# A change to a kernel

A Trainium2 kernel in raw Bass. Each change is traced through the code before it is run; then its result is given, and at the end why.

## The inputs

From the reference program:

~~~python
kernel_name = 'mk_gnn_ffn_d1_gnn_r32_8a2679'
~~~

The reference program's inputs, by name, type and shape:

~~~text
x: float32 [3125, 256]
src: int32 [53125]
dst: int32 [53125]
L0_gnn_W: float32 [256, 256]
L0_ffn_router_w: float32 [8, 256]
L0_ffn_w1: float32 [8, 256, 256]
L0_ffn_b1: float32 [8, 256]
L0_ffn_w2: float32 [8, 256, 256]
L0_ffn_b2: float32 [8, 256]
~~~

## The kernel

This version passes the check below. Parts that the changes do not touch are left out, as marked.

~~~python
import concourse.bass as bass
from concourse import mybir
from contextlib import ExitStack
F32 = mybir.dt.float32
F16 = mybir.dt.float16
I32 = mybir.dt.int32
U32 = mybir.dt.uint32
ALU = mybir.AluOpType
ACT = mybir.ActivationFunctionType
AXX = mybir.AxisListType.X
P = 128
def gnn_moe(nc, x, src, dst, W, router_w, w1, b1, w2, b2, out):
    N, D = x.shape
    E = src.shape[0]
    NE = router_w.shape[0]
    KD = D // P
    NT = -(-N // P)
    NP = NT * P
# ... lines 19 to 33 left out
    BT = 5
    NB = NT // BT
# ... lines 36 to 47 left out
    with ctx:
        def sb(name, shape, dt):
            return ctx.enter_context(nc.sbuf_tensor(name, shape, dt))
        def sem(name):
            return ctx.enter_context(nc.semaphore(name))
        X = sb("X", [P, NT, D], F32)
        identf = sb("identf", [P, P], F32)
# ... lines 55 to 61 left out
        emax = sb("emax", [P, 2, 2 * NE], F32)
        etop = sb("etop", [2 * NE, 4], F32)
        eexp = sb("eexp", [2 * NE, 2], I32)
        epow = sb("epow", [2 * NE, 4], I32)
        ediag = sb("ediag", [2 * NE, 4, 2 * NE], F32)
        bmax = sb("bmax", [2 * NE, 2], F32)
# ... lines 68 to 70 left out
        wpow = sb("wpow", [1, 2], I32)
        deg = sb("deg", [P, NT], F32)
        stats = sb("stats", [P, NT, 6], F32)
        mean = sb("mean", [P, NT], F32)
        rstd = sb("rstd", [P, NT], F32)
        lt1 = sb("lt1", [P, NT], F32)
# ... lines 77 to 82 stand in the diff
        ARENA = 57600
        arena = sb("arena", [P, ARENA], F16)
# ... lines 85 to 87 left out
        H = arena[:, o:o + 2 * NT * D].rearrange("p (s t d) -> p s t d", s=2, t=NT)
# ... lines 89 to 95 left out
        YR = 6
        HB = 3
        GT = 8
        REG = NP + P
        ROW = 2 * D + 8
        MT = (2 * N - NE) // P + NE
        assert MT % GT == 0 and MT // GT <= 7
        NGR = MT // GT
        MUL = BT * NE
        taken = [0]
        def half(cols):
            taken[0] += cols
            return arena[:, taken[0] - cols:taken[0]]
        wparts = half(NE * 2 * 2 * KD * D).rearrange("p (e o s w) -> p e o s w", e=NE, o=2, s=2)
        rows16 = half(2 * BT * ROW).rearrange("p (c q w) -> p c q w", c=2, q=BT)
        xn2 = half(2 * BT * D * 2).bitcast(F32).rearrange("p (t d) -> p t d", d=D)
        yplanes = arena[:, 0:2 * NT * 2 * D].bitcast(F32).rearrange("p (t k d) -> p t k d", k=2, d=D)
# ... lines 113 to 115 left out
        ysb = half(YR * 2 * D).bitcast(F32).rearrange("p (u d) -> p u d", d=D)
# ... lines 117 to 120 left out
        def lay(base, first, end):
            at = [first]
# ... lines 123 to 158 left out
        wf = second[:, 0:2 * NE * 2 * KD * D].bitcast(F32).rearrange("p (e o w) -> p e o w", e=NE, o=2)
# ... lines 160 to 164 left out
        keywI = late(P, [NG], I32)
# ... lines 166 to 168 left out
        tail = lay(arena, 2 * P * NCH, 2 * ARENA)
        rowm = tail(1, [NCH], F32)
# ... lines 171 to 177 stand in the diff
        rev8 = moe(P, [BT, NE], F32)
        eoff = moe(P, [BT, NE], F32)
        elist = moe(P, [MT, NE], F32)
        tok2 = moe(P, [NT], I32)
        jtab = moe(P, [MT], F32)
# ... lines 183 to 185 left out
        logits = moe(P, [BT, NE], F32)
        probs = moe(P, [BT, NE], F32)
# ... lines 188 to 194 stand in the diff
        carry = moe(P, [NE], F32)
# ... lines 196 to 218 stand in the diff
        ydown = moe(P, [NE], F32)
        padrow = sb("padrow", [1, TAB - EP], F32)
# ... lines 221 to 236 left out
        ones = sb("ones", [2 * NE, P], F32)
        zerosh = sb("zerosh", [P, P], F16)
        rwT = sb("rwT", [P, KD, NE], F32)
# ... lines 240 to 242 left out
        bank = [ctx.enter_context(nc.psum_tensor(f"bank{i}", [P, 512], F32)) for i in range(8)]
        xs = nc.dram_tensor("dispatched_rows", [NE * REG + P, ROW // 2], I32, kind="Internal").ap()
        ybuf = nc.dram_tensor("expert_rows", [2 * NP, D], F32, kind="Internal").ap()
        edge_table = nc.dram_tensor("edge_table", [TAB, 1], F32, kind="Internal").ap()
# ... lines 247 to 250 left out
        s_b2 = sem("output_biases_loaded")
        s_const = sem("constants_ready")
        s_v = sem("vector_chain")
# ... lines 254 to 301 left out
        s_disp = [sem("even_chunks_dispatched"), sem("odd_chunks_dispatched")]
        s_xt = [sem(f"tile_rows_loaded_{u}") for u in range(XR)]
        s_inf = [sem(f"tile_notes_loaded_{g}") for g in range(NGR)]
        s_ret = [sem(f"expert_rows_returned_{u}") for u in range(YR)]
        s_tabs = sem("expert_tables_ready")
        s_n2 = sem("second_normalised_rows_ready")
        s_tr2 = sem("second_row_transposes_in_psum")
        s_xT2 = sem("second_row_transposes_copied")
        s_lg = sem("logits_in_psum")
        s_ex = sem("shifted_logits_ready")
        s_exd = sem("exponentials_ready")
# ... lines 313 to 322 stand in the diff
        s_emax = sem("largest_expert_weights_ready")
        s_erow = sem("largest_expert_weights_in_psum")
        s_epow = sem("powers_of_two_ready")
        s_espread = sem("powers_of_two_in_psum")
        s_es = sem("powers_of_two_copied")
        s_whi = sem("first_weight_parts_ready")
        s_wlo = sem("second_weight_parts_ready")
        s_ct = sem("expert_counts_in_psum")
        s_list = sem("tile_list_ready")
        s_tail = sem("row_ends_known")
        s_zero = sem("row_ends_cleared")
# ... lines 334 to 339 left out
        s_yd = sem("expert_outputs_scaled")
        s_idx2 = sem("return_rows_known")
        s_planes = [sem(f"expert_rows_loaded_{c}") for c in range(NB)]
        s_fin = sem("outputs_ready")
# ... lines 344 to 355 left out
        AFTER_SET = {1: 0, 3: 1, 5: 2, 7: 3}
        XUP = float(1 << 11)
# ... lines 358 to 368 stand in the diff
            AHEAD = 2
            for q in range(AHEAD):
                rows(0, q)
            with eng.Fori(0, NT // 5 - 1) as i:
# ... lines 373 to 376 left out
            for q in range(5):
                if q + AHEAD < 5:
                    rows(NT // 5 - 1, q + AHEAD)
                features(NT // 5 - 1, q)
        def chunk_at(t):
# ... lines 382 to 387 stand in the diff
            rest = E - whole * EQ * P
            sp.wait_ge(s_pad, 3)
# ... lines 390 to 402 left out
            sp.dma_start(X[0:cut, FULL, :], x[FULL * P:FULL * P + cut, :]).then_inc(s_x, 16)
            sp.dma_start(X[cut:TAIL, FULL, :], x[FULL * P + cut:N, :]).then_inc(s_x, 16)
# ... lines 405 to 419 left out
            def load_expert(e):
                for o, dram in enumerate((w1, w2)):
                    sp.dma_start(wf[:, bass.ds(e, 1), o, :].rearrange("p a (k c) -> p (a k) c", k=KD),
                                 dram[bass.ds(e, 1), :, :].rearrange("a (k p) c -> p (a k) c", p=P)).then_inc(s_ew, 16)
            load_expert(0)
# ... lines 425 to 441 stand in the diff
            def load_rows(j, row):
                u = j % XR
                if j >= XR:
# ... lines 445 to 456 stand in the diff
                sp.wait_ge(s_ret[u], 16 * len(range(u, MT, YR)))
            sp.wait_ge(s_y, MT)
            planes = ybuf.rearrange("(t p k) d -> p t k d", p=P, k=2)
            for c in range(NB):
                sp.dma_start(yplanes[:, c * BT:(c + 1) * BT, :, :], planes[:, c * BT:(c + 1) * BT, :, :]).then_inc(s_planes[c], 16)
            for c in range(NB):
                sp.wait_ge(s_fin, (c + 1) * BT)
                n = BT if c < NB - 1 else BT - 1
                t = c * BT
                sp.dma_start(out[t * P:(t + n) * P, :].rearrange("(t p) c -> p t c", p=P),
                             X[:, t:t + n, :]).then_inc(s_out, 16)
            sp.dma_start(out[FULL * P:FULL * P + cut, :], X[0:cut, FULL, :]).then_inc(s_out, 16)
            sp.dma_start(out[FULL * P + cut:N, :], X[cut:TAIL, FULL, :]).then_inc(s_out, 16)
            sp.wait_ge(s_out, 16 * (NB + 2))
        @block.gpsimd
        def _(pool):
# ... lines 473 to 476 left out
            pool.memset(X[:, FULL, :], 0.0).then_inc(s_pad, 1)
# ... lines 478 to 503 left out
            rows = edge_table.rearrange("(a b) o -> a (b o)", b=P)
# ... lines 505 to 509 left out
            for h in range(NH):
                n = min(P, NG - h * P)
                pool.indirect_dma_start(grow[0:n, h, :], None, rows,
                                        bass.IndirectOffsetOnAxis(cgI[0:n, h:h + 1], 0)).then_inc(s_grow, 16)
            def gather_windows():
                for h in range(NH):
                    n = min(P, NG - h * P)
                    pool.indirect_dma_start(wrows[0:n, h, :], None, edge_table,
                                            bass.IndirectOffsetOnAxis(startI[0:n, h:h + 1], 0)).then_inc(s_wg, 16)
# ... lines 519 to 537 left out
            def table(ins):
                k[0] += 1
                ins.then_inc(s_tabs, 1)
            def count_up(tile, pattern, mult, base=0):
                table(pool.iota(tile, pattern=pattern, base=base, channel_multiplier=mult,
                                allow_small_or_imprecise_dtypes=True))
            count_up(rev8[:], [[0, BT], [-1, NE]], 0, NE)
            count_up(eoff[:], [[0, BT], [REG, NE]], 0)
            count_up(tok2[:], [[2 * P, NT]], 2)
            table(pool.memset(trif[:], 1.0))
# ... lines 548 to 554 stand in the diff
            table(pool.affine_select(out=tri[:], in_=trif[:], compare_op=ALU.is_gt, fill=0.0, base=0,
                                     pattern=[[1, P]], channel_multiplier=-1))
            count_up(jtab[:], [[1, MT]], 0)
            count_up(elist[:], [[0, MT], [1, NE]], 0)
            assert k[0] == TABS
            for c in range(NB):
                pool.wait_ge(s_xhi, (c + 1) * BT)
                pool.wait_ge(s_xlo, (c + 1) * BT)
                pool.wait_ge(s_pos, c + 1)
                for q in range(BT):
                    for w in range(2):
                        t = c * BT + q
                        pool.indirect_dma_start(xs, bass.IndirectOffsetOnAxis(posI[:, t, w:w + 1], 0),
                                                rows16[:, c % 2, q, :].bitcast(I32), None, bounds_check=NE * REG - 1,
                                                oob_is_err=False).then_inc(s_disp[c % 2], 16)
            for j in range(MT):
                if j % GT == 0:
                    pool.wait_ge(s_idx2, j // GT + 1)
                pool.wait_ge(s_yd, j + 1)
# ... lines 574 to 579 stand in the diff
            act.sem_inc(s_at[0], 16)
            act.sem_inc(s_at[1], 16)
# ... lines 582 to 584 left out
            act.activation(WT[:], bank[5][:, :].rearrange("p (k n) -> p k n", k=KD), ACT.Copy).then_inc(s_wTc, 1)
            act.activation(rwT[:], bank[6][:, 0:KD * NE].rearrange("p (k n) -> p k n", k=KD), ACT.Copy).then_inc(s_wTc, 1)
            act.activation(b1T[:], bank[6][:, 64:64 + KD * NE].rearrange("p (k n) -> p k n", k=KD),
                           ACT.Copy).then_inc(s_wTc, 1)
            act.wait_ge(s_x, 16 * (FULL // 6 + 2))
            for t in range(NT):
                act.wait_ge(s_sum, t + 1)
                act.activation(xn[:, t % 5, :], X[:, t, :], ACT.Copy, accum_out=lt1[:, t:t + 1]).then_inc(s_sum, 1)
            act.wait_ge(s_sum, NT + 5)
            act.activation(lt3[:], lt1[:], ACT.Copy, scale=-1.0 / D).then_inc(s_sum, 1)
# ... lines 595 to 600 left out
            act.activation(lt1[:], lt2[:], ACT.Copy, scale=1.0 / D, bias=EPS).then_inc(s_var, 1)
# ... lines 602 to 604 left out
            act.activation(deg[:], bank[7][:, 0:NT], ACT.Sqrt, bias=1.0).then_inc(s_sqrt, 1)
            def copy_rows(i, q):
                act.wait_ge(s_tr, i * 5 + (q + 1 + HR))
                act.activation(xT[:, q, :, :], row_slot(q).rearrange("p (k n) -> p k n", k=KD),
                               ACT.Copy).then_inc(s_xT, 1)
            def copy_features(i, q):
# ... lines 611 to 617 left out
                act.activation(hself[:, q, :], feat_slot(q), ACT.Copy, scale=rs2[:, bass.ds(t, 1)]).then_inc(s_hself, 1)
            act.wait_ge(s_rs, 1)
            feature_loop(act, copy_rows, copy_features)
            def copy_counts(r, t):
                act.wait_ge(s_at[t % 2], r * (16 * PER[t % 2]) + transposed(t))
                for g in range(SPT):
                    act.wait_ge(s_cnt, r * NS + (t * SPT + g + 1 + CF))
                    act.activation(CNT[:, t % 2, :].rearrange("p (a d) -> p a d", a=NT)[:, :, g * SD:(g + 1) * SD],
                                   bank[g % CB][:, 0:NT * SD].rearrange("p (a d) -> p a d", a=NT),
                                   ACT.Copy).then_inc(s_cc, 1)
# ... lines 628 to 633 left out
            act.activation(lt2[:], lt1[:], ACT.Sqrt).then_inc(s_std, 1)
            def copy_chunk(c):
# ... lines 636 to 644 stand in the diff
                for q in range(BT):
                    t = c * BT + q
                    act.activation(rows16[:, c % 2, q, 0:D], xn2[:, t % (2 * BT), :], ACT.Copy,
                                   scale=XUP).then_inc(s_xhi, 1)
# ... lines 649 to 669 stand in the diff
                if j >= 2:
                    act.wait_ge(s_hlo, j - 1)
                for f in range(KD):
                    act.activation(hidf[:, j % 2, f * P:(f + 1) * P], bank[j % HB][:, f * P:(f + 1) * P], ACT.Gelu,
                                   bias=b1t[:, f, j:j + 1], scale=tab[:, 0, j:j + 1]).then_inc(s_gelu, 1)
                act.wait_ge(s_gelu, 2 * j + 2)
                if j >= HB:
# ... lines 677 to 682 stand in the diff
            dve.sem_inc(s_aa, AF)
            count = [0]
            def link(ins):
                count[0] += 1
                ins.then_inc(s_v, 1)
                dve.wait_ge(s_v, count[0])
# ... lines 689 to 691 left out
            dve.scalar_tensor_tensor(eval_[:], fdst[:], float(NP), fsrc[:], ALU.mult, ALU.add).then_inc(s_val, 1)
            dve.wait_ge(s_val, 1)
            dve.tensor_reduce(chmax[:], eval_[:].rearrange("p (q e) -> p q e", q=EQ), AXX, ALU.max).then_inc(s_val, 1)
# ... lines 695 to 710 left out
            dve.tensor_reduce(wmax[:, 0:1], Wsb.rearrange("p h c -> p (h c)"), AXX, ALU.max).then_inc(s_wmax, 1)
            dve.tensor_reduce(wmax[:, 1:2], Wsb.rearrange("p h c -> p (h c)"), AXX, ALU.min).then_inc(s_wmax, 1)
# ... lines 713 to 735 left out
            with dve.Fori(0, P // 32) as i:
                for u in range(32):
                    j = i * 32 + u
                    dve.tensor_scalar(lowhot[:, bass.ds(j, 1), :].rearrange("p o c -> p (o c)"), lowh[:],
                                      iotaf[:, bass.ds(j, 1)], None, ALU.is_equal).then_inc(s_hots, 1)
# ... lines 741 to 748 left out
            dve.scalar_tensor_tensor(start[:], cg[:], float(P), ng[:], ALU.mult, ALU.add).then_inc(s_start, 1)
# ... lines 750 to 784 left out
            def normalise(base, i, q):
# ... lines 786 to 788 left out
                dve.tensor_scalar(xn[:, q, :], xt, mean[:, bass.ds(t, 1)], rstd[:, bass.ds(t, 1)],
                                  ALU.subtract, ALU.mult).then_inc(s_xn, 1)
            def split_features(i, q):
# ... lines 792 to 794 left out
                dve.scalar_tensor_tensor(part[:, 1, :], feat_slot(q), rsup[:, bass.ds(t, 1)], part[:, 0, :],
                                         ALU.mult, ALU.subtract).then_inc(s_hc, 1)
# ... lines 797 to 815 left out
            with dve.Fori(0, R) as r:
# ... lines 817 to 867 left out
                for t in range(NT, NT + SHIFT):
# ... lines 869 to 871 left out
                    if ab == NB - 1:
                        dve.wait_ge(s_aa, r * AGR + (ab * NT + (c + 1) * BT + AF))
                        for q in range(BT):
                            dve.bn_stats(stats[:, c * BT + q, :], X[:, c * BT + q, :]).then_inc(s_stat, 1)
# ... lines 876 to 878 left out
            wide8 = lambda a: a.unsqueeze(2).to_broadcast([P, BT, NE])
            def normalise_chunk(c):
# ... lines 881 to 892 stand in the diff
            def second_rows(c):
                for q in range(BT):
                    t = c * BT + q
                    dve.wait_ge(s_xhi, t + 1)
                    dve.scalar_tensor_tensor(rows16[:, c % 2, q, D:2 * D], xn2[:, t % (2 * BT), :], XUP,
                                             rows16[:, c % 2, q, 0:D], ALU.mult, ALU.subtract).then_inc(s_xlo, 1)
            def pick(c):
                note = rows16[:, c % 2, :, 2 * D:ROW].bitcast(F32)
# ... lines 901 to 914 left out
                link(dve.tensor_reduce(m12[:, 2, :], eq[:], AXX, ALU.max))
                link(dve.tensor_tensor(hot2[:], rev8[:], wide8(m12[:, 2, :]), ALU.is_equal))
                link(dve.tensor_tensor(picked[:], hot1[:], hot2[:], ALU.add))
                if c == NB - 1:
                    link(dve.tensor_scalar(picked[:, BT - 1, :], picked[:, BT - 1, :], live[:], None, ALU.mult))
                dve.tensor_copy(hots16[:], picked[:]).then_inc(s_hs, 1)
# ... lines 921 to 933 stand in the diff
            def place(c):
                dve.wait_ge(s_rk, c + 1)
                rk = bank[6][:, c * MUL:(c + 1) * MUL].rearrange("p (q e) -> p q e", e=NE)
                link(dve.tensor_tensor(ranks[:], rk, eoff[:], ALU.add))
                if c == NB - 1:
                    link(dve.tensor_scalar(ranks[:, BT - 1, :], ranks[:, BT - 1, :], dead[:], None, ALU.add))
                dve.tensor_tensor(eq[:], ranks[:], hot1[:], ALU.mult)
                link(dve.tensor_tensor(ranks[:], ranks[:], hot2[:], ALU.mult))
# ... lines 942 to 969 stand in the diff
            link(dve.tensor_tensor(tiles[0:1, :], n[0:1, :], eoff[0:1, 0, :], ALU.add))
            dve.tensor_copy(tailI[:], tiles[0:1, :]).then_inc(s_tail, 1)
            dve.wait_ge(s_tail, 1)
            link(dve.tensor_scalar(tiles, n, float(P - 1), None, ALU.add))
            link(dve.tensor_copy(countsI[:], tiles))
# ... lines 975 to 979 left out
            gd, hu, ej, first, cnt, yd = (tab[:, i, :] for i in range(6))
# ... lines 981 to 990 left out
            dve.tensor_copy(rowI[:], first[0:1, :]).then_inc(s_list, 1)
            dve.wait_ge(s_list, 1)
            def select(out, val):
                link(dve.tensor_tensor(tsel2[:], tsel[:], per_tile(val), ALU.mult))
                link(dve.tensor_reduce(out, tsel2[:], AXX, ALU.add))
            link(dve.tensor_tensor(tsel[:], elist[:], per_expert(ej), ALU.is_equal))
            select(first, n)
# ... lines 998 to 1020 stand in the diff
            select(yd, ydown[:])
# ... lines 1022 to 1033 stand in the diff
                link(dve.tensor_tensor(samef[:, at], infos[:, at, 1], ej[:, at], ALU.is_equal))
# ... lines 1035 to 1044 stand in the diff
                                         hid[:, j % HB, 0, :], ALU.mult, ALU.subtract).then_inc(s_hlo, 1)
            def scale_rows(j):
# ... lines 1047 to 1054 stand in the diff
                    if j % GT == 0:
                        read_notes(j // GT)
                if j >= LAG:
                    scale_rows(j - LAG)
            for c in range(NB):
# ... lines 1060 to 1067 stand in the diff
            pe.sem_inc(s_cnt, CF)
            pe.sem_inc(s_ag, 1)
            pe.sem_inc(s_tr, HR)
# ... lines 1071 to 1079 left out
            mm(bank[1][:, 0:NCH], ones[0:1, :], rowp[:], start=True, stop=True).then_inc(s_mb, 1)
# ... lines 1081 to 1093 left out
            mm(bank[4][:, 0:2], ones[0:1, :], wpow[:].bitcast(F32), start=True, stop=True).then_inc(s_wb, 1)
# ... lines 1095 to 1104 left out
            mm(bank[7][:, 0:NT], zerosh[:], zerosh[:, 0:NT], start=False, stop=True).then_inc(s_deg, 1)
# ... lines 1106 to 1110 left out
            def rows(i, q):
# ... lines 1112 to 1172 left out
            pe.wait_ge(s_tabs, TABS)
            def turn_rows(c):
                for q in range(BT):
                    t = c * BT + q
                    pe.wait_ge(s_n2, t + 1)
# ... lines 1178 to 1195 stand in the diff
                for d in range(1, BT):
# ... lines 1197 to 1240 stand in the diff
                for f in range(KD):
                    for k in range(KD):
                        for a, (sw, sx) in enumerate(PARTS):
                            last = mm(bank[j % HB][:, f * P:(f + 1) * P],
                                      wparts[:, bass.ds(expert[j], 1), 0, sw, k * D + f * P:k * D + (f + 1) * P].rearrange("p e w -> p (e w)"),
# ... lines 1246 to 1248 left out
            def outputs(j):
                pe.wait_ge(s_hlo, j + 1)
                if j >= 4:
                    pe.wait_ge(s_yd, j - 3)
# ... lines 1253 to 1280 left out
~~~

## The check

Each version is built for the chip and then run in the instruction-level simulator with its race detector on. The run must end, and the outputs must be finite and agree with the reference within bounds. A version can fail by a data race, a semaphore race, a deadlock, NaN or inf, wrong values, a read of memory that it has not written, or a refusal by the build. The simulator fills memory that was never written with NaN and refuses most reads of bytes that still belong to an earlier tile.

## Change 1, to the kernel above

~~~diff
--- before.py
+++ after.py
@@ -77,6 +77,7 @@
         lt2 = sb("lt2", [P, NT], F32)
         xn = sb("xn", [P, 5, D], F32)
         xT = sb("xT", [P, 5, KD, P], F32)
+        turned = (xT, xn[:].rearrange("p q (k n) -> p q k n", k=KD))
         Wsb = xT[:, 0:KD, :, :].rearrange("p h k n -> p h (k n)")
         rw = xT[0:NE, KD, :, :].rearrange("p k n -> p (k n)")
         b1s = xT[0:NE, KD + 1, :, :].rearrange("p k n -> p (k n)")
@@ -171,7 +172,10 @@
         rowp = tail(1, [NCH], F32)
         grow = tail(P, [NH, P], F32)
         moe = lay(arena, MOE, 2 * ARENA)
-        b2blk = moe(MUL, [BT, D], F32)
+        ejI = moe(1, [MT], I32)
+        rowI = moe(1, [MT], I32)
+        tailI = moe(1, [NE], I32)
+        b2rep = moe(P, [NE, D], F32)
         tri = moe(P, [P], F16)
         ones16 = moe(P, [P], F16)
         trif = moe(P, [P], F32)
@@ -188,7 +192,6 @@
         eq = moe(P, [BT, NE], F32)
         hot1 = moe(P, [BT, NE], F32)
         hot2 = moe(P, [BT, NE], F32)
-        comb = moe(P, [BT, NE], F32)
         picked = moe(P, [BT, NE], F32)
         ranks = moe(P, [BT, NE], F32)
         hots16 = moe(P, [BT, NE], F16)
@@ -196,23 +199,20 @@
         carry16 = moe(P, [2, NE], F16)
         m12 = moe(P, [4, BT], F32)
         posI = moe(P, [NT, 2], I32)
-        cT = moe(MUL, [P], F32)
+        cw = moe(P, [NT, 2], F32)
+        xgain = moe(P, [NT], F32)
+        xshift = moe(P, [NT], F32)
         counts = moe(P, [4, NE], F32)
         countsI = moe(P, [NE], I32)
         tsel = moe(P, [MT, NE], F32)
         tsel2 = moe(P, [MT, NE], F32)
         tab = moe(P, [8, MT], F32)
         zrow = moe(P, [ROW // 2], I32)
-        tailI = moe(1, [NE], I32)
-        ejI = moe(1, [MT], I32)
-        rowI = moe(1, [MT], I32)
         badI = moe(P, [MT], I32)
-        infos = moe(P, [MT, 4], F32)
+        infos = moe(P, [MT, 2], F32)
         otherI = moe(P, [MT], I32)
         samef = moe(P, [MT], F32)
         idxI = moe(P, [MT], I32)
-        cs = moe(P, [MT], F32)
-        cs2 = moe(P, [MT], F32)
         b1t = moe(P, [KD, MT], F32)
         spread = moe(P, [4, 2 * NE], F32)
         gdown = moe(P, [NE], F32)
@@ -313,10 +313,7 @@
         s_hs = sem("picked_experts_ready")
         s_rk = sem("ranks_in_psum")
         s_pos = sem("row_positions_ready")
-        s_cT = sem("combine_transposes_in_psum")
-        s_cTc = sem("combine_transposes_copied")
-        s_bias = sem("bias_terms_in_psum")
-        s_biasd = sem("bias_terms_added")
+        s_xup = sem("residual_rows_added")
         s_xhi = sem("first_row_parts_ready")
         s_xlo = sem("second_row_parts_ready")
         s_ew = sem("expert_weights_loaded")
@@ -358,11 +355,22 @@
         LAG = 2
         TABS = 13
         EXPO1 = float(127 + 15 + 126)
+        HI = (range(0), range(0, 4), range(4, 8), range(8, 12), range(12, 2 * NE))
+        LO = (range(0), range(0), range(0, 3), range(3, 6), range(6, 10))
+        ZEROS = NE + 1 + -(-2 * (NP - N) // P)
         EXPO = float(127 + 15 + 126 - (D.bit_length() - 1))
+        def expert_values(engine, tensor, g, top):
+            return nc.values_load_multi_w_load_instructions(
+                tensor[0:1, g * GT:(g + 1) * GT], engines=(engine,), min_val=0, max_val=top,
+                skip_runtime_bounds_check_because="the list of tiles is clamped where it is made")[1]
         def half_slot(q):
             return bank[4 + q % 4][:, 0:D]
         def row_slot(q):
             return bank[q][:, 0:D]
+        def turn_slot(c, q):
+            return bank[q][:, c % 2 * D:(c % 2 + 1) * D]
+        def logit_slot(c):
+            return bank[7 - 2 * (c % 2)][:, c * MUL:(c + 1) * MUL]
         def feat_slot(q):
             return bank[q][:, D:2 * D]
         def feature_loop(eng, rows, features):
@@ -382,6 +390,8 @@
             return ((t - SHIFT) // BT, (t - SHIFT) % BT) if t >= SHIFT else None
         def transposed(t):
             return 16 * (t // 2) + 16
+        def load_notes(eng, j, row):
+            eng.dma_start(infos[:, j, :], xs[bass.ds(row, P), D:D + 2].bitcast(F32)).then_inc(s_inf[j // GT], 16)
         @block.sync
         def _(sp):
             whole = E // (EQ * P)
@@ -425,17 +435,19 @@
             with sp.Fori(1, NE) as e:
                 load_expert(e)
             sp.wait_ge(s_tabs, TABS)
-            for q in range(BT):
-                sp.dma_start(b2blk[q * NE:(q + 1) * NE, q, :], b2).then_inc(s_b2, 16)
+            sp.dma_start(b2rep[:].rearrange("p e d -> p (e d)"),
+                         b2.rearrange("e d -> (e d)").unsqueeze(0).to_broadcast([P, NE * D])).then_inc(s_b2, 16)
             sp.dma_start(xs[NE * REG:NE * REG + P, :], zrow[:]).then_inc(s_zero, 16)
             for a in range(2 * N, 2 * NP, P):
                 n = min(P, 2 * NP - a)
                 sp.dma_start(ybuf[a:a + n, :], zrow[0:n, 0:D].bitcast(F32)).then_inc(s_zero, 16)
             sp.wait_ge(s_tail, 1)
-            ends = [sp.value_load(tailI[0:1, x:x + 1], min_val=x * REG, max_val=x * REG + NP) for x in range(NE)]
+            ends = nc.values_load_multi_w_load_instructions(
+                tailI[0:1, :], engines=(mybir.EngineType.SP,), min_val=0, max_val=NE * REG,
+                skip_runtime_bounds_check_because="an expert has at most as many rows as there are nodes")[1]
             for end in ends:
                 sp.dma_start(xs[bass.ds(end, P), :], zrow[:]).then_inc(s_zero, 16)
-            sp.wait_ge(s_zero, 16 * (NE + 1 + -(-2 * (NP - N) // P)))
+            sp.wait_ge(s_zero, 16 * ZEROS)
             for half in range(2):
                 sp.wait_ge(s_disp[half], 16 * 2 * BT * ((NB + 1 - half) // 2))
             sp.wait_ge(s_list, 1)
@@ -445,12 +457,11 @@
                     sp.wait_ge(s_hid, j - XR + 1)
                 sp.dma_start_transpose(xts[:, u, :, :], xs[bass.ds(row, P), 0:D].bitcast(F16)).then_inc(s_xt[u], 16)
             for g in range(NGR):
-                at = [sp.value_load(rowI[0:1, j:j + 1], min_val=0, max_val=NE * REG) for j in range(g * GT, (g + 1) * GT)]
+                at = expert_values(mybir.EngineType.SP, rowI, g, NE * REG)
                 for u in range(GT // 2):
                     load_rows(g * GT + u, at[u])
-                for u in range(GT):
-                    j = g * GT + u
-                    sp.dma_start(infos[:, j, :], xs[bass.ds(at[u], P), D:ROW // 2].bitcast(F32)).then_inc(s_inf[g], 16)
+                for u in range(0, GT, 2):
+                    load_notes(sp, g * GT + u, at[u])
                 for u in range(GT // 2, GT):
                     load_rows(g * GT + u, at[u])
             for u in range(YR):
@@ -548,7 +559,7 @@
             table(pool.memset(ones16[:], 1.0))
             table(pool.memset(carry[:], 0.0))
             table(pool.memset(carry16[:], 0.0))
-            table(pool.memset(b2blk[:], 0.0))
+            table(pool.memset(rows16[:, :, :, 2 * D:ROW], 0.0))
             table(pool.memset(zrow[:], 0))
             count_up(lane[:], [[0, 1]], 1)
             pool.wait_ge(s_tabs, k[0])
@@ -574,6 +585,11 @@
                 pool.indirect_dma_start(ybuf, bass.IndirectOffsetOnAxis(idxI[:, j:j + 1], 0),
                                         ysb[:, j % YR, :], None, bounds_check=2 * NP - 1,
                                         oob_is_err=False).then_inc(s_ret[j % YR], 16)
+                if j == 0:
+                    pool.wait_ge(s_xlo, NT)
+                if j < NT:
+                    pool.tensor_scalar(X[:, j, :], X[:, j, :], xgain[:, j:j + 1], xshift[:, j:j + 1],
+                                       ALU.mult, ALU.add).then_inc(s_xup, 1)
         @block.scalar
         def _(act):
             act.sem_inc(s_cc, CB)
@@ -636,9 +652,9 @@
                 for q in range(BT):
                     t = c * BT + q
                     act.wait_ge(s_tr2, t + 1)
-                    if c:
-                        act.wait_ge(s_lg, c)
-                    act.activation(xT[:, q, :, :], row_slot(q).rearrange("p (k n) -> p k n", k=KD),
+                    if c >= 2:
+                        act.wait_ge(s_lg, c - 1)
+                    act.activation(turned[c % 2][:, q, :, :], turn_slot(c, q).rearrange("p (k n) -> p k n", k=KD),
                                    ACT.Copy).then_inc(s_xT2, 1)
                 if c >= 2:
                     act.wait_ge(s_disp[c % 2], 16 * 2 * BT * (c // 2))
@@ -649,21 +665,25 @@
             def exponentials(c):
                 act.wait_ge(s_ex, c + 1)
                 act.activation(probs[:], logits[:], ACT.Exp).then_inc(s_exd, 1)
-            def copy_combine(c):
-                act.wait_ge(s_cT, c + 1)
-                act.activation(cT[:], bank[5][0:MUL, 0:P], ACT.Copy).then_inc(s_cTc, 1)
+            def first_parts(c):
+                for n in HI[c]:
+                    x, o = n // 2, n % 2
+                    act.wait_ge(s_es, 1)
+                    act.activation(wparts[:, x, o, 0, :], wf[:, x, o, :], ACT.Copy,
+                                   scale=spread[:, 0, x + o * NE:x + o * NE + 1]).then_inc(s_whi, 1)
             copy_chunk(0)
             for c in range(NB):
-                exponentials(c)
                 if c + 1 < NB:
                     copy_chunk(c + 1)
-                copy_combine(c)
-            act.wait_ge(s_es, 1)
-            act.wait_ge(s_ew, 16 * 2 * NE)
-            for x in range(NE):
-                for o in range(2):
-                    act.activation(wparts[:, x, o, 0, :], wf[:, x, o, :], ACT.Copy,
-                                   scale=spread[:, 0, x + o * NE:x + o * NE + 1]).then_inc(s_whi, 1)
+                exponentials(c)
+                first_parts(c)
+            act.wait_ge(s_list, 1)
+            act.wait_ge(s_zero, 16 * ZEROS)
+            for half in range(2):
+                act.wait_ge(s_disp[half], 16 * 2 * BT * ((NB + 1 - half) // 2))
+            rows_at = expert_values(mybir.EngineType.Activation, rowI, 0, NE * REG)
+            for u in range(1, GT, 2):
+                load_notes(act, u, rows_at[u])
             act.wait_ge(s_scal, 1)
             for j in range(MT):
                 act.wait_ge(s_hid, j + 1)
@@ -677,6 +697,12 @@
                     act.wait_ge(s_y, j - HB + 1)
                 act.activation(hid[:, j % HB, 0, :], hidf[:, j % 2, :], ACT.Copy,
                                scale=tab[:, 1, j:j + 1]).then_inc(s_hhi, 1)
+                g = j // GT + 1
+                if g < NGR:
+                    if j % GT == 0:
+                        rows_at = expert_values(mybir.EngineType.Activation, rowI, g, NE * REG)
+                    if j % 2:
+                        load_notes(act, g * GT + j % GT, rows_at[j % GT])
         @block.vector
         def _(dve):
             dve.sem_inc(s_hc, HR)
@@ -881,12 +907,12 @@
                 for q in range(BT):
                     t = c * BT + q
                     if c >= 2:
-                        dve.wait_ge(s_bias, c - 1)
+                        dve.wait_ge(s_tr2, t - 2 * BT + 1)
                         dve.wait_ge(s_xhi, t - 2 * BT + 1)
                     dve.tensor_scalar(xn2[:, t % (2 * BT), :], X[:, t, :], mean[:, t:t + 1], rstd[:, t:t + 1],
                                       ALU.subtract, ALU.mult).then_inc(s_n2, 1)
             def shift_logits(c):
-                lg = bank[7][:, c * MUL:(c + 1) * MUL].rearrange("p (q e) -> p q e", e=NE)
+                lg = logit_slot(c).rearrange("p (q e) -> p q e", e=NE)
                 dve.wait_ge(s_lg, c + 1)
                 link(dve.tensor_reduce(m12[:, 0, :], lg, AXX, ALU.max))
                 dve.tensor_tensor(logits[:], lg, wide8(m12[:, 0, :]), ALU.subtract).then_inc(s_ex, 1)
@@ -921,13 +947,9 @@
                 link(dve.tensor_tensor(m12[:, 2, :], m12[:, 0, :], m12[:, 1, :], ALU.add))
                 link(dve.tensor_scalar(m12[:, 2, :], m12[:, 2, :], 1e-12, None, ALU.max))
                 link(dve.reciprocal(m12[:, 3, :], m12[:, 2, :]))
-                dve.tensor_tensor(note[:, :, 2], m12[:, 0, :], m12[:, 3, :], ALU.mult)
-                dve.tensor_tensor(note[:, :, 3], m12[:, 1, :], m12[:, 3, :], ALU.mult)
+                dve.tensor_tensor(cw[:, c * BT:(c + 1) * BT, 0], m12[:, 0, :], m12[:, 3, :], ALU.mult)
+                dve.tensor_tensor(cw[:, c * BT:(c + 1) * BT, 1], m12[:, 1, :], m12[:, 3, :], ALU.mult)
                 dve.tensor_copy(note[:, :, 0].bitcast(I32), tok2[:, c * BT:(c + 1) * BT])
-                link(dve.tensor_tensor(comb[:], picked[:], probs[:], ALU.mult))
-                if c:
-                    dve.wait_ge(s_cT, c)
-                dve.tensor_tensor(comb[:], comb[:], wide8(m12[:, 3, :]), ALU.mult).then_inc(s_hs, 1)
                 link(dve.tensor_reduce(counts[:, 0, :], picked[:].rearrange("p q e -> p e q"), AXX, ALU.add))
                 link(dve.tensor_tensor(carry[:], carry[:], counts[:, 0, :], ALU.add))
                 dve.tensor_copy(carry16[:, (c + 1) % 2, :], carry[:]).then_inc(s_hs, 1)
@@ -942,28 +964,56 @@
                 with nc.allow_low_precision(reason="sums of one exact integer and zeros"):
                     dve.tensor_reduce(posI[:, c * BT:(c + 1) * BT, 0], eq[:], AXX, ALU.add)
                     dve.tensor_reduce(posI[:, c * BT:(c + 1) * BT, 1], ranks[:], AXX, ALU.add).then_inc(s_pos, 1)
-            def add_bias(c):
-                dve.wait_ge(s_bias, c + 1)
-                for q in range(BT):
-                    t = c * BT + q
-                    last = dve.tensor_tensor(X[:, t, :], X[:, t, :], feat_slot(q), ALU.add)
-                last.then_inc(s_biasd, 1)
+            def second_parts(pieces):
+                for n in pieces:
+                    x, o = n // 2, n % 2
+                    dve.wait_ge(s_whi, n + 1)
+                    dve.scalar_tensor_tensor(wparts[:, x, o, 1, :], wf[:, x, o, :],
+                                             spread[:, 0, x + o * NE:x + o * NE + 1], wparts[:, x, o, 0, :],
+                                             ALU.mult, ALU.subtract).then_inc(s_wlo, 1)
+            def largest_weights():
+                dve.wait_ge(s_ew, 16 * 2 * NE)
+                for o in range(2):
+                    last = dve.tensor_reduce(emax[:, 0, o * NE:(o + 1) * NE], wf[:, :, o, :], AXX, ALU.max,
+                                             apply_absolute_value=True)
+                last.then_inc(s_emax, 1)
+            def weight_powers():
+                dve.wait_ge(s_erow, 1)
+                link(dve.tensor_reduce(etop[:, 0:1], bank[6][0:2 * NE, 0:P], AXX, ALU.max))
+                link(dve.scalar_tensor_tensor(etop[:, 1:2], etop[:, 0:1], float(D), bmax[:, 0:1], ALU.mult, ALU.add))
+                link(dve.tensor_scalar(eexp[:], etop[:, 0:2].bitcast(I32), 23, None, ALU.arith_shift_right))
+                link(dve.tensor_copy(etop[:, 2:4], eexp[:]))
+                link(dve.tensor_scalar(etop[:, 2:4], etop[:, 2:4], -1.0, EXPO1, ALU.mult, ALU.add))
+                link(dve.tensor_scalar(etop[:, 0:2], etop[:, 2:4], 253.0, float(1 << 23), ALU.min, ALU.mult))
+                link(dve.tensor_scalar(etop[:, 2:4], etop[:, 0:2], -1.0, 254.0 * (1 << 23), ALU.mult, ALU.add))
+                link(dve.tensor_copy(epow[:], etop[:]))
+                for c in range(4):
+                    last = dve.tensor_scalar(ediag[:, c, :], identf[0:2 * NE, 0:2 * NE], epow[:, c:c + 1].bitcast(F32),
+                                             None, ALU.mult)
+                last.then_inc(s_epow, 1)
+            def spread_powers():
+                dve.wait_ge(s_espread, 1)
+                link(dve.tensor_copy(spread[:], bank[6][:, 256:256 + 4 * 2 * NE].rearrange("p (c e) -> p c e", c=4)))
+                dve.tensor_tensor(ydown[:], spread[:, 3, 0:NE], spread[:, 2, NE:2 * NE], ALU.mult)
+                dve.tensor_scalar(gdown[:], spread[:, 2, 0:NE], 1.0 / XUP, None, ALU.mult).then_inc(s_es, 1)
             link(dve.tensor_scalar(live[:], lane[:], float(TAIL), None, ALU.is_lt))
             link(dve.tensor_scalar(dead[:], live[:], -1.0e6, 1.0e6, ALU.mult, ALU.add))
             normalise_chunk(0)
+            dve.tensor_scalar(xgain[:], rstd[:], 1.0, None, ALU.add)
+            link(dve.scalar_tensor_tensor(xshift[:], mean[:], -1.0, rstd[:], ALU.mult, ALU.mult))
+            normalise_chunk(1)
+            largest_weights()
+            weight_powers()
             for c in range(NB):
                 shift_logits(c)
                 second_rows(c)
-                if c + 1 < NB:
-                    normalise_chunk(c + 1)
+                if c == 0:
+                    spread_powers()
                 pick(c)
+                second_parts(LO[c])
                 place(c)
-                add_bias(c)
-            dve.wait_ge(s_ew, 16 * 2 * NE)
-            for o in range(2):
-                last = dve.tensor_reduce(emax[:, 0, o * NE:(o + 1) * NE], wf[:, :, o, :], AXX, ALU.max,
-                                         apply_absolute_value=True)
-            last.then_inc(s_emax, 1)
+                if c + 2 < NB:
+                    normalise_chunk(c + 2)
             dve.wait_ge(s_ct, 1)
             n, tiles, ends = (counts[:, i, :] for i in range(3))
             link(dve.tensor_copy(n, bank[7][:, 256:256 + NE]))
@@ -998,23 +1048,6 @@
             link(dve.tensor_tensor(cnt, first, cnt, ALU.subtract))
             link(dve.tensor_scalar(cnt, cnt, lane[:], None, ALU.is_le))
             dve.tensor_scalar(badI[:], cnt, -1.0, None, ALU.mult)
-            dve.wait_ge(s_erow, 1)
-            link(dve.tensor_reduce(etop[:, 0:1], bank[5][0:2 * NE, P:2 * P], AXX, ALU.max))
-            link(dve.scalar_tensor_tensor(etop[:, 1:2], etop[:, 0:1], float(D), bmax[:, 0:1], ALU.mult, ALU.add))
-            link(dve.tensor_scalar(eexp[:], etop[:, 0:2].bitcast(I32), 23, None, ALU.arith_shift_right))
-            link(dve.tensor_copy(etop[:, 2:4], eexp[:]))
-            link(dve.tensor_scalar(etop[:, 2:4], etop[:, 2:4], -1.0, EXPO1, ALU.mult, ALU.add))
-            link(dve.tensor_scalar(etop[:, 0:2], etop[:, 2:4], 253.0, float(1 << 23), ALU.min, ALU.mult))
-            link(dve.tensor_scalar(etop[:, 2:4], etop[:, 0:2], -1.0, 254.0 * (1 << 23), ALU.mult, ALU.add))
-            link(dve.tensor_copy(epow[:], etop[:]))
-            for c in range(4):
-                last = dve.tensor_scalar(ediag[:, c, :], identf[0:2 * NE, 0:2 * NE], epow[:, c:c + 1].bitcast(F32),
-                                         None, ALU.mult)
-            last.then_inc(s_epow, 1)
-            dve.wait_ge(s_espread, 1)
-            link(dve.tensor_copy(spread[:], bank[6][:, 256:256 + 4 * 2 * NE].rearrange("p (c e) -> p c e", c=4)))
-            dve.tensor_tensor(ydown[:], spread[:, 3, 0:NE], spread[:, 2, NE:2 * NE], ALU.mult)
-            dve.tensor_scalar(gdown[:], spread[:, 2, 0:NE], 1.0 / XUP, None, ALU.mult).then_inc(s_es, 1)
             dve.wait_ge(s_es, 1)
             select(gd, gdown[:])
             select(hu, spread[:, 1, 0:NE])
@@ -1022,12 +1055,7 @@
             select(b1t[:, 0, :], b1T[:, 0, :])
             select(b1t[:, 1, :], b1T[:, 1, :])
             dve.sem_inc(s_scal, 1)
-            for x in range(NE):
-                for o in range(2):
-                    dve.wait_ge(s_whi, 2 * x + o + 1)
-                    dve.scalar_tensor_tensor(wparts[:, x, o, 1, :], wf[:, x, o, :],
-                                             spread[:, 0, x + o * NE:x + o * NE + 1], wparts[:, x, o, 0, :],
-                                             ALU.mult, ALU.subtract).then_inc(s_wlo, 1)
+            second_parts(range(LO[-1][-1] + 1, 2 * NE))
             def read_notes(g):
                 at = slice(g * GT, (g + 1) * GT)
                 dve.wait_ge(s_inf[g], 16 * GT)
@@ -1035,10 +1063,6 @@
                 link(dve.tensor_scalar(otherI[:, at], samef[:, at], -1.0, 1.0, ALU.mult, ALU.add))
                 link(dve.tensor_tensor(idxI[:, at], infos[:, at, 0].bitcast(I32), otherI[:, at], ALU.add))
                 dve.tensor_tensor(idxI[:, at], idxI[:, at], badI[:, at], ALU.bitwise_or).then_inc(s_idx2, 1)
-                dve.tensor_tensor(cs[:, at], infos[:, at, 2], samef[:, at], ALU.mult)
-                link(dve.tensor_tensor(cs2[:, at], infos[:, at, 3], otherI[:, at], ALU.mult))
-                link(dve.tensor_tensor(cs[:, at], cs[:, at], cs2[:, at], ALU.add))
-                link(dve.tensor_tensor(cs[:, at], cs[:, at], yd[:, at], ALU.mult))
             def second_hidden(j):
                 dve.wait_ge(s_hhi, j + 1)
                 dve.scalar_tensor_tensor(hid[:, j % HB, 1, :], hidf[:, j % 2, :], tab[:, 1, j:j + 1],
@@ -1047,8 +1071,13 @@
                 dve.wait_ge(s_y, j + 1)
                 if j >= YR:
                     dve.wait_ge(s_ret[j % YR], 16 * (j // YR))
-                dve.tensor_scalar(ysb[:, j % YR, :], bank[3 + j % 4][:, 0:D], cs[:, j:j + 1], None,
-                                  ALU.mult).then_inc(s_yd, 1)
+                if j % GT == 0:
+                    chosen[0] = expert_values(mybir.EngineType.DVE, ejI, j // GT, NE - 1)
+                dve.scalar_tensor_tensor(ysb[:, j % YR, :], bank[3 + j % 4][:, 0:D], yd[:, j:j + 1],
+                                         b2rep[:, bass.ds(chosen[0][j % GT], 1), :].rearrange("p o d -> p (o d)"),
+                                         ALU.mult, ALU.add).then_inc(s_yd, 1)
+            chosen = [None]
+            dve.wait_ge(s_b2, 16)
             for j in range(MT + LAG):
                 if j < MT:
                     second_hidden(j)
@@ -1060,8 +1089,11 @@
                 dve.wait_ge(s_planes[c], 16)
                 for q in range(BT):
                     t = c * BT + q
-                    link(dve.tensor_tensor(X[:, t, :], X[:, t, :], yplanes[:, t, 0, :], ALU.add))
-                    dve.tensor_tensor(X[:, t, :], X[:, t, :], yplanes[:, t, 1, :], ALU.add).then_inc(s_fin, 1)
+                    dve.wait_ge(s_xup, t + 1)
+                    link(dve.scalar_tensor_tensor(X[:, t, :], yplanes[:, t, 0, :], cw[:, t, 0:1], X[:, t, :],
+                                                  ALU.mult, ALU.add))
+                    dve.scalar_tensor_tensor(X[:, t, :], yplanes[:, t, 1, :], cw[:, t, 1:2], X[:, t, :],
+                                             ALU.mult, ALU.add).then_inc(s_fin, 1)
         @block.tensor
         def _(pe):
             mm = pe.matmul
@@ -1178,18 +1210,18 @@
                     if c:
                         pe.wait_ge(s_xT2, t - BT + 1)
                     for k in range(KD):
-                        last = pe.transpose(row_slot(q)[:, k * P:(k + 1) * P], xn2[:, t % (2 * BT), k * P:(k + 1) * P], identf[:])
+                        last = pe.transpose(turn_slot(c, q)[:, k * P:(k + 1) * P], xn2[:, t % (2 * BT), k * P:(k + 1) * P], identf[:])
                     last.then_inc(s_tr2, 1)
             def route(c):
                 for q in range(BT):
                     t = c * BT + q
                     pe.wait_ge(s_xT2, t + 1)
                     for k in range(KD):
-                        last = mm(bank[7][:, t * NE:(t + 1) * NE], xT[:, q, k, :], rwT[:, k, :],
+                        last = mm(logit_slot(c)[:, q * NE:(q + 1) * NE], turned[c % 2][:, q, k, :], rwT[:, k, :],
                                   start=(k == 0), stop=(k == KD - 1))
                 last.then_inc(s_lg, 1)
             def rank(c):
-                pe.wait_ge(s_hs, 3 * c + 1)
+                pe.wait_ge(s_hs, 2 * c + 1)
                 base = bank[6][:, c * MUL:(c + 1) * MUL]
                 flat = hots16[:].rearrange("p q e -> p (q e)")
                 mm(base, tri[:], flat, start=True, stop=False)
@@ -1197,44 +1229,30 @@
                     mm(base[:, d * NE:MUL], ones16[:], flat[:, 0:MUL - d * NE], start=False, stop=False)
                 mm(base.rearrange("p (q e) -> p q e", e=NE), ones16[:],
                    carry16[:, c % 2, :].unsqueeze(1).to_broadcast([P, BT, NE]), start=False, stop=True).then_inc(s_rk, 1)
-            def bias(c):
-                pe.wait_ge(s_hs, 3 * c + 2)
-                if c:
-                    pe.wait_ge(s_cTc, c)
-                    pe.wait_ge(s_biasd, c)
-                pe.transpose(bank[5][0:MUL, 0:P], comb[:].rearrange("p q e -> p (q e)"), identf[:]).then_inc(s_cT, 1)
-                for q in range(BT):
-                    mm(feat_slot(q), identf[:], xn2[:, (c * BT + q) % (2 * BT), :], start=True, stop=False)
-                    if q == 0:
-                        pe.wait_ge(s_cTc, c + 1)
-                        pe.wait_ge(s_b2, 16 * BT)
-                    last = mm(feat_slot(q), cT[:], b2blk[:, q, :], start=False, stop=True)
-                last.then_inc(s_bias, 1)
             turn_rows(0)
             route(0)
-            for c in range(NB):
-                if c + 1 < NB:
-                    turn_rows(c + 1)
-                rank(c)
-                if c + 1 < NB:
-                    route(c + 1)
-                bias(c)
-            pe.wait_ge(s_hs, 3 * NB)
-            mm(bank[7][:, 256:256 + NE], ones16[:], carry16[:, NB % 2, :], start=True, stop=True).then_inc(s_ct, 1)
+            turn_rows(1)
             pe.wait_ge(s_emax, 1)
-            mm(bank[5][0:2 * NE, P:2 * P], emax[:, 0, :], identf[:], start=True, stop=True).then_inc(s_erow, 1)
+            mm(bank[6][0:2 * NE, 0:P], emax[:, 0, :], identf[:], start=True, stop=True).then_inc(s_erow, 1)
             pe.wait_ge(s_epow, 1)
             mm(bank[6][:, 256:256 + 8 * NE], ones[:], ediag[:].rearrange("p c e -> p (c e)"),
                start=True, stop=True).then_inc(s_espread, 1)
+            for c in range(NB):
+                if c + 1 < NB:
+                    route(c + 1)
+                rank(c)
+                if c + 2 < NB:
+                    turn_rows(c + 2)
+            pe.wait_ge(s_hs, 2 * NB)
+            mm(bank[7][:, 256:256 + NE], ones16[:], carry16[:, NB % 2, :], start=True, stop=True).then_inc(s_ct, 1)
             PARTS = ((0, 0), (0, 1), (1, 0))
             pe.wait_ge(s_list, 1)
             pe.wait_ge(s_wlo, 2 * NE)
-            pe.wait_ge(s_biasd, NB)
             expert = {}
             def hidden(j):
                 if j % GT == 0:
-                    for u in range(GT):
-                        expert[j + u] = pe.value_load(ejI[0:1, j + u:j + u + 1], min_val=0, max_val=NE - 1)
+                    for u, value in enumerate(expert_values(mybir.EngineType.PE, ejI, j // GT, NE - 1)):
+                        expert[j + u] = value
                 pe.wait_ge(s_xt[j % XR], 16 * (j // XR + 1))
                 if j >= HB:
                     pe.wait_ge(s_gelu, 2 * (j - HB + 1))
~~~

### Trace

**Step 1. Inventory.**
- `turned`: second holder of transposed rows, over `xn`.
- `moe`: `ejI`, `rowI`, `tailI` first; `b2blk` becomes `b2rep`; `comb`, `cT`, `cs`, `cs2` go; `cw`, `xgain`, `xshift` come; `infos` has two columns.
- Semaphores: four combine/bias ones go, `s_xup` comes.
- Helpers: `HI`, `LO`, `ZEROS`, `expert_values`, `turn_slot`, `logit_slot`, `load_notes`.
- SP: one bias DMA, multi-register loads, even notes only.
- Pool: memset of the note columns of `rows16`; residual update of `X`.
- ACT: reordered chunks, early `wparts` halves, odd notes.
- DVE: weight powers early, `second_parts` interleaved, bias added in `scale_rows`, weighting at the end.
- PE: `turn_slot`, `logit_slot`, no `bias`, early `erow`/`espread` in bank 6.

**Step 2. Sizes.** `feat_slot` as `D:2*D` of a 512-column bank with the `KD` use gives D=256. Five `HI` entries with `BT=5` give NB=5, NT=25. The dynamic PE pattern fits NE=8, MUL=40, MT=56, NGR=7. HI covers 0..15. LO covers 0..9, and `second_parts(range(10,16))` the rest: 16 `s_wlo` increments, as PE awaits.

**Step 3. Space.** `b2rep` takes 8192 bytes against 5120. Removed: `comb` 160, `cT` 512, `cs`/`cs2` 448, half of `infos` 448. Added: 400. Net is about +1.9 KB in `moe`. `MOE` and the end check are in left-out lines, so no total can be formed.

**Step 4. PSUM banks 0..4.** Could PE write one half of bank q while ACT reads the other? The Trainium skill's PSUM page says different columns of one bank and quadrant still collide. `turn_rows(1)` at q=0 has t=5 and waits `s_xT2 >= 1`, the copy of tile 0 from that bank; t=24 waits 20. ACT waits `s_tr2 >= t+1`. The two strictly alternate per bank.

**Step 5. Banks 5 and 7.** `route(1)` writes bank 5 while DVE reads bank 7. `route(2)` returns to bank 7 after `rank(0)`, which waited `s_hs >= 1`, an increment issued after the linked work of `pick(0)`; `pick(0)` also needs `s_exd`, which follows the reading subtraction through `s_ex`. `route(3)` follows `rank(1)` likewise. Columns reach 200, and the count product at 256 waits `s_hs >= 10`.

**Step 6. Bank 6.** `erow` writes columns 0:128 after `s_emax`. DVE reduces them, then `s_epow` admits the 256:320 product. `rank(0)` waits `s_hs >= 1`, and `pick(0)` follows the linked copy in `spread_powers`. Later `rank(c)` waits for `pick(c)`, after `place(c-1)` read the bank through a link.

**Step 7. `s_hs` counts.** Increments are the `hots16` copy and the `carry16` copy, two per chunk. Waits are 1, 3, 5, 7, 9 and finally 10. `carry16[c%2]` was written at increment 2c. `hots16` is rewritten only after `place` waited `s_rk`.

**Step 8. Cycle among PE, ACT and DVE?** First trip: DVE emits n2=10 and then `s_emax`. PE does `turn_rows(0)`, `route(0)`, `turn_rows(1)` with copies from `copy_chunk(0)`, then `erow` and `espread`. ACT runs `copy_chunk(1)`, then `exponentials(0)`, since `s_lg=1` already stands. DVE `pick(0)` goes on; `route(1)` has s_xT2=10, `rank(0)` releases `place(0)`, and `normalise_chunk(2)` follows.
Middle, c=2: `pick(2)` needs s_exd=3, behind `copy_chunk(3)`, behind `turn_rows(3)`, which needs n2=20 from after `place(1)` and comes after `rank(1)`. Dispatch of chunk 1 needs `s_pos=2`, which is also done. `second_parts(0..2)` needs s_whi=3, and `first_parts(1)` gave 4.
Last: `copy_chunk(4)` needs n2=25 after `place(2)`. LO[4] needs whi=10, and `first_parts(3)` gave 12. No cycle.

**Step 9. Holders reused.** `turned[c%2]` was read by `route(c-2)`; ACT waits `s_lg >= c-1`. For `xn`, the first write comes after `s_tr2 >= 6`, behind PE's earlier use. `xn2` slot t-10 has three readers: PE by the `s_tr2` wait, ACT by `s_xhi`, and DVE's own `second_rows(c-2)`, separated by linked instructions.

**Step 10. Weights.** ACT lost its `s_ew` wait. `s_es` descends from `s_emax`, and DVE waited `s_ew` at 256 before that. `spread` is linked before `s_es`. `wparts` occupies fp16 columns 0:16384, `rows16` 16384:21584, `xn2` to 26704: disjoint.

**Step 11. Notes.** ROW=520, so `D:D+2` in int32 is token and first expert. Dispatch sends all four note words; the Pool memset fills the other two. Does that memset hit live arena data? It is the one table write outside `moe`. Pool's waits before the tables and the extents of the aggregation buffers are in left-out lines, so this is undecided. Against DVE's notes, the `s_tabs` order is also in unprinted DVE lines.

**Step 12. Note loads.** `s_inf[g]` gets four SP and four ACT DMAs, 128 in all; DVE awaits 128, the full sum, so no partial count is taken for completion. ACT first waits `s_list`, `s_zero` at `16*ZEROS`, and s_disp 480 and 320. Group 1 odd notes are issued at j=1,3,5,7; DVE reads them at j=8. Group 6 is issued at j=41..47.

**Step 13. Outputs.** `ysb = bank*yd + b2rep[e]`, with `chosen` reloaded at j=0,8,..,48 from `ejI`, and `s_b2 >= 16` is one DMA. Only in0 is PSUM. Multiplying by `cw` afterwards gives weight times (y+b2), as before. Plane 0 is the first expert through `otherI`, matching `cw[...,0]`.

**Step 14. Residual.** `X*(1+rstd) - mean*rstd` equals X + xn2. Pool waits `s_xlo >= 25`, after all normalise reads and both statistics tensors. The scalars lie in SBUF and Pool touches no PSUM. `s_xup` reaches 25 by j=24, and the DVE tail waits t+1.

**Step 15. Removed waits.** `s_biasd` guarded banks 0..4; `route(4)` now waits s_xT2=25, and `s_wlo >= 16` puts DVE past its readings of banks 5 and 6.

**Step 16. Weighing.** Every printed chain closes. The riskiest new access is the Pool memset of `rows16`, where only unseen waits could show a race; the riskiest printed one is Pool's in-place write of `X`, closed by `pool.wait_ge(s_xlo, NT)` and `dve.wait_ge(s_xup, t + 1)`. The forecast is a pass, with residual doubt on the memset and on arena space.

Verdict before the run: it passes the check (chance of passing: 69 in 100).

### Result

The version passed the check. It also gave the right result on a Trainium2 chip.

## Why change 1 passed

A near version failed with a data race:

~~~text
PsumBankConflict: PSUM bank conflict (core 0): PE WRITE(bank7) and the earlier DVE READ(bank7) both use PSUM bank 7, partitions 0-31, and nothing orders them: the earlier instruction is DVE instruction #567 and engine PE is only synchronized with DVE instructions through #566.
Prior Instruction I-5489 : DVE TensorReduce wait:S[logits_in_psum]>=1 out=[dt.float32@arena_set+21568:[[28800, 128], [1, 5]]] in=[dt.float32@bank7_set:[[512, 128], [8, 5], [1, 8]]] op=AluOpType.max axis=AxisListType.X  update:S[vector_chain]++1
[cut]
~~~

From that version to this one (the hunks that bear on the fault; one other is left out):

~~~diff
--- before.py
+++ after.py
@@ -370,4 +370,6 @@
         def turn_slot(c, q):
             return bank[q][:, c % 2 * D:(c % 2 + 1) * D]
+        def logit_slot(c):
+            return bank[7 - 2 * (c % 2)][:, c * MUL:(c + 1) * MUL]
         def feat_slot(q):
             return bank[q][:, D:2 * D]
@@ -911,5 +913,5 @@
                                       ALU.subtract, ALU.mult).then_inc(s_n2, 1)
             def shift_logits(c):
-                lg = bank[7][:, c * MUL:(c + 1) * MUL].rearrange("p (q e) -> p q e", e=NE)
+                lg = logit_slot(c).rearrange("p (q e) -> p q e", e=NE)
                 dve.wait_ge(s_lg, c + 1)
                 link(dve.tensor_reduce(m12[:, 0, :], lg, AXX, ALU.max))
@@ -1002,12 +1004,11 @@
             normalise_chunk(1)
             largest_weights()
+            weight_powers()
             for c in range(NB):
                 shift_logits(c)
                 second_rows(c)
+                if c == 0:
+                    spread_powers()
                 pick(c)
-                if c == 0:
-                    weight_powers()
-                if c == 1:
-                    spread_powers()
                 second_parts(LO[c])
                 place(c)
@@ -1207,6 +1208,6 @@
                     t = c * BT + q
                     pe.wait_ge(s_n2, t + 1)
-                    if c >= 2:
-                        pe.wait_ge(s_xT2, t - 2 * BT + 1)
+                    if c:
+                        pe.wait_ge(s_xT2, t - BT + 1)
                     for k in range(KD):
                         last = pe.transpose(turn_slot(c, q)[:, k * P:(k + 1) * P], xn2[:, t % (2 * BT), k * P:(k + 1) * P], identf[:])
@@ -1217,5 +1218,5 @@
                     pe.wait_ge(s_xT2, t + 1)
                     for k in range(KD):
-                        last = mm(bank[7][:, t * NE:(t + 1) * NE], turned[c % 2][:, q, k, :], rwT[:, k, :],
+                        last = mm(logit_slot(c)[:, q * NE:(q + 1) * NE], turned[c % 2][:, q, k, :], rwT[:, k, :],
                                   start=(k == 0), stop=(k == KD - 1))
                 last.then_inc(s_lg, 1)
@@ -1233,13 +1234,12 @@
             turn_rows(1)
             pe.wait_ge(s_emax, 1)
-            mm(bank[5][0:2 * NE, P:2 * P], emax[:, 0, :], identf[:], start=True, stop=True).then_inc(s_erow, 1)
+            mm(bank[6][0:2 * NE, 0:P], emax[:, 0, :], identf[:], start=True, stop=True).then_inc(s_erow, 1)
+            pe.wait_ge(s_epow, 1)
+            mm(bank[6][:, 256:256 + 8 * NE], ones[:], ediag[:].rearrange("p c e -> p (c e)"),
+               start=True, stop=True).then_inc(s_espread, 1)
             for c in range(NB):
                 if c + 1 < NB:
                     route(c + 1)
                 rank(c)
-                if c == 0:
-                    pe.wait_ge(s_epow, 1)
-                    mm(bank[6][:, 256:256 + 8 * NE], ones[:], ediag[:].rearrange("p c e -> p (c e)"),
-                       start=True, stop=True).then_inc(s_espread, 1)
                 if c + 2 < NB:
                     turn_rows(c + 2)
~~~

The easiest place to break was a chunk's logits. `route(c + 1)` is issued before `rank(c)`, so PE can write the next logits while DVE still reads the present ones. The near version wrote every chunk to bank 7. Its PE had waited `s_emax`, whose increment ends `largest_weights()`; the next DVE instruction there is the first `tensor_reduce` of `shift_logits(0)`. This fits the message: read #567 against synchronisation through #566. The PE write is likely `route(1)`, as the message cuts off its id.

`return bank[7 - 2 * (c % 2)][:, c * MUL:(c + 1) * MUL]` sends `route(1)` to bank 5. Bank 7 returns in `route(2)`, after `rank(0)` met `pe.wait_ge(s_hs, 2 * c + 1)`, which `pick(0)` releases after `shift_logits(0)`. `route(3)` returns to bank 5 after `rank(1)`.

The deciding rule, in both the message and the Trainium skill's page on PSUM, is that two engines need order on a bank and quadrant, even at different columns. The same rule applies to `turn_slot`: both halves share a bank, and `pe.wait_ge(s_xT2, t - BT + 1)` orders ACT's copy before the next transpose. The near version waited only from `c >= 2`. The version passed the simulator and, separately, gave the right result on the chip.

The trace in hindsight. The forecast was right. Step 5 decided it, with step 4 for the transpose banks. Step 8 gives a wrong gate: "`exponentials(0)`, since `s_lg=1` already stands". The code waits `s_ex >= 1`, which DVE raises after `s_lg`; the order still has no cycle. The remaining counts recompute, among them the 1904 bytes of net growth, 480 and 320 for `s_disp`, 128 for `s_inf`, and 16 for `s_wlo`. Step 2's NE=8 was a fit; the message's 5 by 8 read confirms it. Step 5's need of `s_exd`, step 3's missing total and step 11's arena overlap rest on left-out lines, as does its "one table write outside `moe`", since the declaration of `lane` is not printed. The pass settles space for this build and shows no race at the memset in the simulator.

To carry over. When PE work for the next chunk is moved ahead of another engine's read of the present chunk, check each shared PSUM bank for a wait that covers that read, because separate columns of one bank and quadrant do not separate the accesses.
